# Software-pipelining the ScalarE and VectorE work of the shared-expert loop in the routing phase

A Trainium2 kernel in raw Bass, reviewed for correctness before it was run.

## The reference

~~~python
import numpy as np
import jax
import jax.numpy as jnp
def _softmax(x, axis=-1):
    return jax.nn.softmax(x, axis=axis)
def _gelu(x):
    return jax.nn.gelu(x, approximate=True)
def _silu(x):
    return jax.nn.silu(x)
def _sigmoid(x):
    return jax.nn.sigmoid(x)
def _layernorm(x, axis=-1, eps=1e-05):
    m = jnp.mean(x, axis=axis, keepdims=True)
    v = jnp.var(x, axis=axis, keepdims=True)
    return (x - m) / jnp.sqrt(v + eps)
def _scatter_add(tgt, idx, src, axis=0):
    return tgt.at[idx].add(src)
def _segment_sum(src, seg, n):
    return jax.ops.segment_sum(src, seg, n)
kernel_name = 'mk_macaron_d1_jaxref_r4_ee4b0e'
def setup_inputs(seed: int=0):
    np.random.seed(seed)
    _w = jnp.asarray
    def _L0_attn_setup():
        import jax, jax.numpy as jnp
        import numpy as np
        D_MODEL = 256
        N_HEADS = 16
        KEY_DIM = D_MODEL // 2
        VAL_DIM = D_MODEL
        HEAD_QK = KEY_DIM // N_HEADS
        HEAD_V = VAL_DIM // N_HEADS
        PROJ_LR = 32
        GATE_LR = 64
        EPS = 1e-05
        key = jax.random.key(seed)
        ks = jax.random.split(key, 16)
        s = 0.02
        B, T = (4, 256)
        return {'x': jax.random.normal(ks[0], (B, T, D_MODEL), jnp.float32), 'mu_x': jax.random.normal(ks[1], (D_MODEL,), jnp.float32) * s, 'W_x1': jax.random.normal(ks[2], (D_MODEL, 5 * PROJ_LR), jnp.float32) * s, 'W_x2': jax.random.normal(ks[3], (D_MODEL, 5, PROJ_LR), jnp.float32) * s, 'x_bias': jax.random.normal(ks[4], (5, D_MODEL), jnp.float32) * s, 'W_r': jax.random.normal(ks[5], (D_MODEL, KEY_DIM), jnp.float32) * s, 'W_w1': jax.random.normal(ks[6], (D_MODEL, GATE_LR), jnp.float32) * s, 'W_w2': jax.random.normal(ks[7], (GATE_LR, KEY_DIM), jnp.float32) * s, 'b_w2': jax.random.normal(ks[8], (KEY_DIM,), jnp.float32) * s, 'W_k': jax.random.normal(ks[9], (D_MODEL, KEY_DIM), jnp.float32) * s, 'W_v': jax.random.normal(ks[10], (D_MODEL, VAL_DIM), jnp.float32) * s, 'W_g': jax.random.normal(ks[11], (D_MODEL, VAL_DIM), jnp.float32) * s, 'u': jax.random.normal(ks[12], (N_HEADS, HEAD_QK), jnp.float32) * s, 'gn_w': jnp.ones((VAL_DIM,), jnp.float32), 'gn_b': jnp.zeros((VAL_DIM,), jnp.float32), 'W_o': jax.random.normal(ks[13], (VAL_DIM, D_MODEL), jnp.float32) * s}
    _L0_attn_in = _L0_attn_setup()
    def _L0_ffn_setup():
        import jax, jax.numpy as jnp
        import numpy as np
        S, B, D = (256, 2, 256)
        E, TOPK = (15, 3)
        F = 256
        FS = 512
        def _uinit(k, shape, out_dim):
            std = out_dim ** (-0.5)
            return jax.random.uniform(k, shape, jnp.float32, -std, std)
        key = jax.random.key(seed)
        ks = jax.random.split(key, 10)
        return {'x': jax.random.normal(ks[0], (S, B, D), jnp.float32), 'gate_w': jax.random.normal(ks[1], (E, D), jnp.float32) * D ** (-0.5), 'fc1_w': _uinit(ks[2], (E, 2 * F, D), 2 * F), 'fc1_b': _uinit(ks[3], (E, 2 * F), 2 * F), 'geglu_mult': jnp.ones((E, F), jnp.float32), 'fc2_w': _uinit(ks[4], (E, D, F), D), 'fc2_b': _uinit(ks[5], (E, D), D), 's_fc1_w': _uinit(ks[6], (2 * FS, D), 2 * FS), 's_fc1_b': _uinit(ks[7], (2 * FS,), 2 * FS), 's_geglu_mult': jnp.ones((FS,), jnp.float32), 's_fc2_w': _uinit(ks[8], (D, FS), D), 's_fc2_b': _uinit(ks[9], (D,), D)}
    _L0_ffn_in = _L0_ffn_setup()
    _d = {'L0_attn_x': _L0_attn_in['x'], 'L0_attn_mu_x': _L0_attn_in['mu_x'], 'L0_attn_W_x1': _L0_attn_in['W_x1'], 'L0_attn_W_x2': _L0_attn_in['W_x2'], 'L0_attn_x_bias': _L0_attn_in['x_bias'], 'L0_attn_W_r': _L0_attn_in['W_r'], 'L0_attn_W_w1': _L0_attn_in['W_w1'], 'L0_attn_W_w2': _L0_attn_in['W_w2'], 'L0_attn_b_w2': _L0_attn_in['b_w2'], 'L0_attn_W_k': _L0_attn_in['W_k'], 'L0_attn_W_v': _L0_attn_in['W_v'], 'L0_attn_W_g': _L0_attn_in['W_g'], 'L0_attn_u': _L0_attn_in['u'], 'L0_attn_gn_w': _L0_attn_in['gn_w'], 'L0_attn_gn_b': _L0_attn_in['gn_b'], 'L0_attn_W_o': _L0_attn_in['W_o'], 'L0_ffn_gate_w': _L0_ffn_in['gate_w'], 'L0_ffn_fc1_w': _L0_ffn_in['fc1_w'], 'L0_ffn_fc1_b': _L0_ffn_in['fc1_b'], 'L0_ffn_geglu_mult': _L0_ffn_in['geglu_mult'], 'L0_ffn_fc2_w': _L0_ffn_in['fc2_w'], 'L0_ffn_fc2_b': _L0_ffn_in['fc2_b'], 'L0_ffn_s_fc1_w': _L0_ffn_in['s_fc1_w'], 'L0_ffn_s_fc1_b': _L0_ffn_in['s_fc1_b'], 'L0_ffn_s_geglu_mult': _L0_ffn_in['s_geglu_mult'], 'L0_ffn_s_fc2_w': _L0_ffn_in['s_fc2_w'], 'L0_ffn_s_fc2_b': _L0_ffn_in['s_fc2_b']}
    _x0 = _d['L0_attn_x']
    _d['L0_attn_x'] = jax.random.normal(jax.random.fold_in(jax.random.key(seed), 1), (1, 4096, 256), dtype=_x0.dtype)
    del _x0
    return _d
def reference(L0_attn_x, L0_attn_mu_x, L0_attn_W_x1, L0_attn_W_x2, L0_attn_x_bias, L0_attn_W_r, L0_attn_W_w1, L0_attn_W_w2, L0_attn_b_w2, L0_attn_W_k, L0_attn_W_v, L0_attn_W_g, L0_attn_u, L0_attn_gn_w, L0_attn_gn_b, L0_attn_W_o, L0_ffn_gate_w, L0_ffn_fc1_w, L0_ffn_fc1_b, L0_ffn_geglu_mult, L0_ffn_fc2_w, L0_ffn_fc2_b, L0_ffn_s_fc1_w, L0_ffn_s_fc1_b, L0_ffn_s_geglu_mult, L0_ffn_s_fc2_w, L0_ffn_s_fc2_b):
    def _L0_attn_ref(x, mu_x, W_x1, W_x2, x_bias, W_r, W_w1, W_w2, b_w2, W_k, W_v, W_g, u, gn_w, gn_b, W_o):
        import jax, jax.numpy as jnp
        import numpy as np
        D_MODEL = 256
        N_HEADS = 16
        KEY_DIM = D_MODEL // 2
        VAL_DIM = D_MODEL
        HEAD_QK = KEY_DIM // N_HEADS
        HEAD_V = VAL_DIM // N_HEADS
        PROJ_LR = 32
        GATE_LR = 64
        EPS = 1e-05
        B, T, D = x.shape
        shifted = jnp.pad(x, ((0, 0), (1, 0), (0, 0)))[:, :T]
        delta = shifted - x
        low = jnp.tanh((x + delta * mu_x) @ W_x1).reshape(B, T, 5, PROJ_LR)
        mus = jnp.einsum('blnr,dnr->blnd', low, W_x2) + x_bias
        xr, xw, xk, xv, xg = [x + delta * mus[:, :, i] for i in range(5)]
        r = (xr @ W_r).reshape(B, T, N_HEADS, HEAD_QK)
        w = (jnp.tanh(xw @ W_w1) @ W_w2 + b_w2).reshape(B, T, N_HEADS, HEAD_QK)
        k = (xk @ W_k).reshape(B, T, N_HEADS, HEAD_QK)
        v = (xv @ W_v).reshape(B, T, N_HEADS, HEAD_V)
        g = xg @ W_g
        w = -jnp.exp(w)
        def step(S, inp):
            r_t, k_t, v_t, w_t = inp
            o_t = jnp.einsum('bhk,bhkv->bhv', r_t, S) + jnp.einsum('bhk,hk,bhk,bhv->bhv', r_t, u, k_t, v_t)
            S = jnp.exp(w_t)[..., None] * S + k_t[..., :, None] * v_t[..., None, :]
            return (S, o_t)
        S0 = jnp.zeros((B, N_HEADS, HEAD_QK, HEAD_V), x.dtype)
        xs = tuple((jnp.moveaxis(t, 1, 0) for t in (r, k, v, w)))
        _, o = jax.lax.scan(step, S0, xs)
        o = jnp.moveaxis(o, 0, 1)
        mean = o.mean(-1, keepdims=True)
        var = o.var(-1, keepdims=True)
        o = ((o - mean) * jax.lax.rsqrt(var + EPS)).reshape(B, T, VAL_DIM)
        o = (o * gn_w + gn_b) * (g * jax.nn.sigmoid(g))
        return o @ W_o
    def _L0_ffn_ref(x, gate_w, fc1_w, fc1_b, geglu_mult, fc2_w, fc2_b, s_fc1_w, s_fc1_b, s_geglu_mult, s_fc2_w, s_fc2_b):
        import jax, jax.numpy as jnp
        import numpy as np
        S, B, D = (256, 2, 256)
        E, TOPK = (15, 3)
        F = 256
        FS = 512
        def _uinit(k, shape, out_dim):
            std = out_dim ** (-0.5)
            return jax.random.uniform(k, shape, jnp.float32, -std, std)
        s, b, d = x.shape
        xt = x.reshape(-1, d)
        T = xt.shape[0]
        logits = xt @ gate_w.T
        scores = jax.nn.softmax(logits, axis=-1)
        topk_w, topk_idx = jax.lax.top_k(scores, TOPK)
        topk_w = topk_w / (jnp.sum(topk_w, axis=-1, keepdims=True) + 1e-20)
        comb = jnp.zeros((T, E), xt.dtype).at[jnp.arange(T)[:, None], topk_idx].add(topk_w)
        h = jnp.einsum('td,efd->etf', xt, fc1_w) + fc1_b[:, None, :]
        xh, g = (h[..., :F], h[..., F:])
        a = jax.nn.gelu(g, approximate=False) * xh * geglu_mult[:, None, :]
        yexp = jnp.einsum('etf,edf->etd', a, fc2_w) + fc2_b[:, None, :]
        y = jnp.einsum('etd,te->td', yexp, comb)
        hs = xt @ s_fc1_w.T + s_fc1_b
        xs, gs = (hs[..., :FS], hs[..., FS:])
        as_ = jax.nn.gelu(gs, approximate=False) * xs * s_geglu_mult
        ys = as_ @ s_fc2_w.T + s_fc2_b
        return (y + ys).reshape(s, b, d)
    x = L0_attn_x
    x = x + 0.5 * _L0_ffn_ref(_layernorm(x, axis=-1), L0_ffn_gate_w, L0_ffn_fc1_w, L0_ffn_fc1_b, L0_ffn_geglu_mult, L0_ffn_fc2_w, L0_ffn_fc2_b, L0_ffn_s_fc1_w, L0_ffn_s_fc1_b, L0_ffn_s_geglu_mult, L0_ffn_s_fc2_w, L0_ffn_s_fc2_b)
    x = x + _L0_attn_ref(_layernorm(x, axis=-1), L0_attn_mu_x, L0_attn_W_x1, L0_attn_W_x2, L0_attn_x_bias, L0_attn_W_r, L0_attn_W_w1, L0_attn_W_w2, L0_attn_b_w2, L0_attn_W_k, L0_attn_W_v, L0_attn_W_g, L0_attn_u, L0_attn_gn_w, L0_attn_gn_b, L0_attn_W_o)
    x = x + 0.5 * _L0_ffn_ref(_layernorm(x, axis=-1), L0_ffn_gate_w, L0_ffn_fc1_w, L0_ffn_fc1_b, L0_ffn_geglu_mult, L0_ffn_fc2_w, L0_ffn_fc2_b, L0_ffn_s_fc1_w, L0_ffn_s_fc1_b, L0_ffn_s_geglu_mult, L0_ffn_s_fc2_w, L0_ffn_s_fc2_b)
    return x
_drawn_inputs = setup_inputs
def setup_inputs(seed=0):
    import zlib
    import numpy as np
    out = dict(_drawn_inputs(seed))
    spreads = {'L0_attn_gn_w': (1.0, 0.6),
     'L0_attn_gn_b': (0.0, 0.8),
     'L0_ffn_geglu_mult': (1.0, 0.6),
     'L0_ffn_s_geglu_mult': (1.0, 0.6)}
    factors = {'L0_attn_mu_x': 8.0,
     'L0_attn_W_x1': 7.526,
     'L0_attn_W_x2': 7.593,
     'L0_attn_x_bias': 8.0,
     'L0_attn_W_w1': 8.0,
     'L0_attn_W_w2': 8.0,
     'L0_attn_b_w2': 42.102,
     'L0_attn_u': 8.0,
     'L0_ffn_fc1_b': 8.0,
     'L0_ffn_s_fc1_b': 8.0}
    for name, (base, spread) in spreads.items():
        noise = np.random.default_rng([zlib.crc32(name.encode()), seed]).standard_normal(out[name].shape)
        drawn = base * np.exp(spread * noise) if base else spread * noise
        out[name] = jnp.asarray(drawn.astype(out[name].dtype))
    for name, factor in factors.items():
        out[name] = (out[name] * factor).astype(out[name].dtype)
    return out
~~~

## The kernel before

This version passed the check below.

Parts that the change does not touch are left out, as marked.

~~~python
import concourse.bass as bass
from concourse import mybir
from contextlib import ExitStack, contextmanager
FP32 = mybir.dt.float32
BF16 = mybir.dt.bfloat16
FP32R = mybir.dt.float32r
I32 = mybir.dt.int32
U32 = mybir.dt.uint32
ALU = mybir.AluOpType
ACT = mybir.ActivationFunctionType
AX = mybir.AxisListType.X
P = 128
T = 4096
D = 256
KD = D // P
E = 15
TOPK = 3
F = 256
KF = F // P
FS = 512
KFS = FS // P
H = 16
DK = 8
DV = 16
LR = 32
GL = 64
EPS = 1e-5
NT = T // P
C = 512
NC = T // C
TC = C // P
NB = T * TOPK // P + E
NB += -NB % 4
NQ = NB // 4
W1 = KD * 2 * F + 2 * KF
NBIAS = E * D + D
B2, BS2 = 0, E * D
MIX_R, MIX_W, MIX_K, MIX_V, MIX_G = range(5)
# ... lines 39 to 60 left out
def macaron_kernel(nc, x, mu_x, W_x1, W_x2, x_biasT, W_r, W_w1, W_w2, b_w2, W_k, W_v, W_g, u, gn_w, gn_b,
# ... lines 62 to 65 left out
    with ctx:
        def dram(name, shape, dt):
            return nc.dram_tensor(name, shape, dt, kind="Internal").ap()
        def sb(name, shape, dt=FP32, scope=ctx):
            return scope.enter_context(nc.sbuf_tensor(name, shape, dt))
        def ps(name, shape, dt=FP32, scope=ctx):
            return scope.enter_context(nc.psum_tensor(name, shape, dt))
        def sem(name):
            in_use.append(nc.alloc_semaphore(name=name))
# ... lines 75 to 98 left out
        s_fill = nc.alloc_semaphore(name="fill")
        turn_experts = sb("turn_experts", [1, NQ], I32)
        def phase_norm():
# ... lines 102 to 109 left out
            with ExitStack() as sc:
# ... lines 111 to 135 left out
                def _(sp):
# ... lines 137 to 164 left out
                    for p in range(2):
                        sp.wait_ge(s_xnout[p], 16 * (NC // 2))
                @block.gpsimd
                def _(pool):
# ... lines 169 to 189 left out
                def _(dve):
# ... lines 191 to 195 left out
                    def turn(h, p, c, prev):
# ... lines 197 to 208 left out
                        for j in range(TC):
                            last = dve.tensor_scalar(xn[p][:, j, :], xin[:, bass.ds(c * TC + j, 1), :], mv[p][:, j, 0:1],
                                                     rs[p][:, j:j + 1], ALU.subtract, ALU.mult)
                        last.then_inc(s_norm, 1)
                        if prev:
# ... lines 214 to 216 left out
                    for n in range(3):
                        if n:
                            ch.link(dve.tensor_tensor(braw[:, :], braw[:, :], bpart[:, n - 1, :], ALU.subtract))
                        dve.tensor_copy(bpart[:, n, :], braw[:, :]).then_inc(s_bpart, 1)
                        dve.wait_ge(s_bpart, n + 1)
                    turn(0, 1, 1, (0, 0))
                    with dve.Fori(1, NC // 2) as h, ch.turns(h - 1, NC // 2 - 1, 2 * 2):
                        turn(h, 0, 2 * h, (h - 1, 1))
                        turn(h, 1, 2 * h + 1, (h, 0))
                    take(NC // 2 - 1, 1)
                @block.scalar
                def _(act):
                    def take(h, p):
# ... lines 230 to 232 left out
                        after(act, s_lg, c - 1)
                        act.activation(xT[p][:, :, :], psT[p][:, :, :], ACT.Copy).then_inc(s_xT, 1)
                        act.wait_ge(s_xT, c + 1)
                        act.dma_start(xnT_v[:, :, bass.ds(c * C, C)], xT[p][:, :, :]).then_inc(s_xTout[p], 16)
                    def turn(h, p, c, prev):
# ... lines 238 to 246 left out
                    for p in range(2):
                        act.wait_ge(s_xTout[p], 16 * (NC // 2))
                    act.wait_ge(s_dummy, 16 * 3)
                @block.tensor
                def _(pe):
                    pe.wait_ge(s_ident, 2)
                    pe.wait_ge(s_gate, 17)
                    def take(h, p):
                        c = 2 * h + p
                        pe.wait_ge(s_xT, c + 1)
                        after(pe, s_lgsb, c - 1)
                        for j in range(TC):
# ... lines 259 to 262 left out
                    def turn(h, p, c, prev):
                        if prev:
                            take(*prev)
                        pe.wait_ge(s_norm, c + 1)
                        after(pe, s_xT, c - 1)
                        for k in range(KD):
                            for j in range(TC):
# ... lines 270 to 273 left out
        def phase_experts(tag, x_src):
            with ExitStack() as we:
                w1 = sb(f"{tag}_w1", [P, E * W1], scope=we)
                w2 = sb(f"{tag}_w2", [P, E * KF * D], scope=we)
                route(tag, x_src, w1, w2)
                experts(tag, w1, w2)
        def route(tag, x_src, w1, w2):
            def s(n):
                return sem(f"{tag}r_{n}")
            s_w, s_gm, s_ws, s_ws2, s_iota, s_idx, s_fold, s_wfold = (
                s(n) for n in ("w", "gm", "ws", "ws2", "iota", "idx", "fold", "wfold"))
            s_xT = [s(f"xT{p}") for p in range(2)]
            s_xr = [s(f"xr{p}") for p in range(2)]
            s_out = [s(f"out{p}") for p in range(2)]
            s_dve, s_hot, s_rank, s_exp, s_soft, s_pos, s_scat = (
                s(n) for n in ("dve", "hot", "rank", "exp", "soft", "pos", "scat"))
            s_h, s_ge, s_a, s_y, s_acc, s_zeroed, s_whi, s_wlo, s_xhi, s_xlo, s_ahi, s_alo = (
                s(n) for n in ("h", "ge", "a", "y", "acc", "zeroed", "whi", "wlo", "xhi", "xlo", "ahi", "alo"))
            s_w1, s_routed = (s(n) for n in ("w1", "routed"))
            with ExitStack() as sc:
                def small(n, shape, dt=FP32):
                    return sb(f"{tag}_{n}", shape, dt, scope=sc)
                ws1 = w2[:, 0:KD * 2 * FS].rearrange("p (k f) -> p k f", k=KD)
                ws2 = w2[:, KD * 2 * FS:KD * 2 * FS + KFS * D].rearrange("p (k d) -> p k d", k=KFS)
                def table(at, *shape):
                    n = 1
# ... lines 300 to 308 left out
                ws1s = small("ws1s", [P, 2, KD, 2 * FS], FP32R)
                ws2s = small("ws2s", [P, 2, KFS, D], FP32R)
                xTs = [small(f"xTs{p}", [P, 2, KD, C], FP32R) for p in range(2)]
                aTs = [small(f"aTs{p}", [P, 2, KFS, C], FP32R) for p in range(2)]
                gms = small("gms", [P, KFS])
                gm = small("gm", [P, E * KF])
                bs1 = small("bs1", [P, 2 * KFS])
                rows = small("rows", [P, TOPK, NT, 2])
                xT = [small(f"xT{p}", [P, KD, C]) for p in range(2)]
                xr = [small(f"xr{p}", [P, TC, D]) for p in range(2)]
                ge = small("ge", [P, 2, C])
                aT = [small(f"aT{q}", [P, C]) for q in range(2)]
                ph = [ps(f"{tag}_ph{q}", [P, 2, C], scope=sc) for q in range(2)]
                py = ps(f"{tag}_py", [P, TC, D], scope=sc)
# ... lines 323 to 350 left out
                def _(sp):
                    def load(h, p):
                        c = 2 * h + p
                        after(sp, s_xlo, c - 1)
                        sp.dma_start(xT[p][:, :, :], xnT_v[:, :, bass.ds(c * C, C)]).then_inc(s_xT[p], 16)
                        after(sp, s_out[p], 16 * h)
                        sp.dma_start(xr[p][:, :, :], x_v[:, bass.ds(c * TC, TC), :]).then_inc(s_xr[p], 16)
# ... lines 358 to 366 left out
                    for e in range(E):
                        sp.dma_start(w2_e[:, e], fc2_wT[e].rearrange("(k p) d -> p k d", p=P)).then_inc(s_w, 16)
                    with sp.Fori(1, NC // 2) as h:
                        for p in range(2):
                            load(h, p)
                    sp.wait_ge(s_w, 16 * E)
                @block.gpsimd
                def _(pool):
# ... lines 375 to 380 left out
                    pool.wait_ge(s_idx, 1)
                    pool.wait_ge(s_fill, 16 if tag == "m1" else 32)
                    pool.wait_ge(s_pos, 2)
                    for i in range(NT):
# ... lines 385 to 396 left out
                def _(dve):
# ... lines 398 to 414 left out
                    def fold():
                        dve.wait_ge(s_ws2, 32)
                        for k in range(KFS):
                            last = dve.tensor_scalar(ws2[:, k, :], ws2[:, k, :], gms[:, k:k + 1], None, ALU.mult)
                        ch.link(last)
                        dve.tensor_copy(ws2s[:, 0, :, :], ws2[:, :, :]).then_inc(s_fold, 1)
                        dve.wait_ge(s_fold, 1)
                        dve.tensor_tensor(ws2s[:, 1, :, :], ws2[:, :, :], ws2s[:, 0, :, :].bitcast(FP32),
                                          ALU.subtract).then_inc(s_fold, 1)
                    def soften():
                        ch.link(dve.memset(keep[:, :, :], 1.0))
                        ch.link(dve.memset(keep[:, :, 0:1], 0.0))
                        ch.link(dve.memset(one_e[:, :], 1.0))
                        dve.tensor_tensor(etop[:, :, :], top[:, :, 0:TOPK].rearrange("p i j -> p j i"),
                                          bcast(top[:, :, 0], 1, TOPK), ALU.subtract)
                        dve.wait_ge(s_hot, 1)
                        dve.tensor_tensor(tmp[:, :, :], logits[:, :, :], bcast(top[:, :, 0], 2, E),
                                          ALU.subtract).then_inc(s_soft, 1)
                    def count():
                        dve.wait_ge(s_rank, 1)
# ... lines 435 to 442 left out
                        ch.link(dve.tensor_tensor_scan(endb[:, :], one_e[:, :], nblk[:, :], 0.0, ALU.mult, ALU.add))
                        ch.link(dve.tensor_tensor(off[:, :], endb[:, :], nblk[:, :], ALU.subtract))
                        ch.link(dve.tensor_scalar(off[:, :], off[:, :], float(P), None, ALU.mult))
                        ch.link(dve.tensor_tensor(inc[:, :, :], inc[:, :, :], tot[:, :, :], ALU.subtract))
                        ch.link(dve.tensor_tensor(inc[:, :, :], inc[:, :, :], bcast(off[:, :], 2, NT), ALU.add))
                        ch.link(dve.tensor_tensor(tot[:, :, :], prank[:, :].rearrange("p (i e) -> p e i", e=E),
                                                  inc[:, :, :], ALU.add))
                    def place():
                        for j in range(TOPK):
                            ch.link(dve.tensor_tensor(inc[:, :, :], hot[:, j, :, :].rearrange("p i e -> p e i"),
                                                      tot[:, :, :], ALU.mult))
                            ch.link(dve.tensor_reduce(posf[:, j, :], inc[:, :, :].rearrange("p e i -> p i e"), AX, ALU.add))
                        ch.link(dve.tensor_copy(posi[:, :, :], posf[:, :, :]))
                        dve.tensor_scalar(spot[:, :, :], posi[:, :, :], P - 1, None, ALU.bitwise_and)
                        ch.link(dve.tensor_scalar(blk[:, :, :], posi[:, :, :], 7, None, ALU.arith_shift_right))
                        dve.scalar_tensor_tensor(pos[:, :, :], spot[:, :, :], float(NB), blk[:, :, :], ALU.mult,
                                                 ALU.add).then_inc(s_pos, 1)
                    def shares():
                        dve.wait_ge(s_exp, 2)
                        ch.link(dve.tensor_reduce(soft[:, :], tmp[:, :, :], AX, ALU.add))
                        ch.link(dve.reciprocal(soft[:, :], soft[:, :]))
                        ch.link(dve.tensor_tensor(etop[:, :, :], etop[:, :, :], bcast(soft[:, :], 1, TOPK), ALU.mult))
                        ch.link(dve.tensor_reduce(soft[:, :], etop[:, :, :].rearrange("p j i -> p i j"), AX, ALU.add))
                        ch.link(dve.tensor_scalar(soft[:, :], soft[:, :], 1e-20, None, ALU.add))
                        ch.link(dve.reciprocal(soft[:, :], soft[:, :]))
                        ch.link(dve.tensor_scalar(soft[:, :], soft[:, :], 0.5, None, ALU.mult))
                        dve.wait_ge(s_idx, 1)
                        dve.tensor_tensor(rows[:, :, :, 1], etop[:, :, :], bcast(soft[:, :], 1, TOPK),
                                          ALU.mult).then_inc(s_pos, 1)
                    def blocks():
                        ch.link(dve.tensor_tensor(past[:, :, :], bcast(iota_b[:, :], 2, E),
                                                  bcast(endb[0:1, :], 1, NB), ALU.is_ge))
                        ch.link(dve.memset(block_expert[:, :], 0.0))
                        ch.link(dve.tensor_reduce(block_expert[:, 1:1 + NB], past[:, :, :], AX, ALU.add))
                        ch.link(dve.tensor_scalar(block_expert[:, :], block_expert[:, :], float(E - 1), None, ALU.min))
                        ch.link(dve.memset(packed[:, :], 0.0))
                        for q in range(6):
                            ch.link(dve.scalar_tensor_tensor(packed[:, :], block_expert[:, q:q + NB - 3:4],
                                                             float(16 ** q), packed[:, :], ALU.mult, ALU.add))
                        dve.tensor_copy(turn_experts[:, :], packed[:, :]).then_inc(s_routed, 1)
                        dve.wait_ge(s_routed, 1)
                    def residual(h, p):
                        dve.wait_ge(s_y, 2 * h + p + 1)
                        dve.wait_ge(s_xr[p], 16 * h + 16)
                        dve.scalar_tensor_tensor(xr[p][:, :, :], py[:, :, :], 0.5, xr[p][:, :, :],
                                                 ALU.mult, ALU.add).then_inc(s_acc, 1)
                    def turn(h, p, between=()):
                        c = 2 * h + p
                        dve.wait_ge(s_xhi, c + 1)
                        dve.wait_ge(s_xT[p], 16 * h + 16)
                        after(dve, s_h, (c - 1) * KFS)
                        dve.tensor_tensor(xTs[p][:, 1, :, :], xT[p][:, :, :], xTs[p][:, 0, :, :].bitcast(FP32),
                                          ALU.subtract).then_inc(s_xlo, 1)
                        after(dve, s_y, c - 1)
                        for f in range(KFS):
                            dve.wait_ge(s_ge, c * KFS + f + 1)
                            dve.scalar_tensor_tensor(
                                aT[f % 2][:, :], ph[f % 2][:, 0, :], bs1[:, f:f + 1], ge[:, f % 2, :],
                                ALU.add, ALU.mult).then_inc(s_a, 1)
                            dve.wait_ge(s_ahi, c * KFS + f + 1)
                            dve.tensor_tensor(aTs[p][:, 1, f, :], aT[f % 2][:, :], aTs[p][:, 0, f, :].bitcast(FP32),
                                              ALU.subtract).then_inc(s_alo, 1)
                            if f < len(between):
                                between[f]()
                            if f == 1 and (p or not isinstance(h, int) or h):
                                residual(h if p else h - 1, 1 - p)
                    dve.wait_ge(s_ws, 32)
                    dve.wait_ge(s_whi, 1)
                    dve.tensor_tensor(ws1s[:, 1, :, :], ws1[:, :, :], ws1s[:, 0, :, :].bitcast(FP32),
                                      ALU.subtract).then_inc(s_wlo, 1)
                    find()
                    turn(0, 0, (mark, fold, soften, count))
                    place()
                    turn(0, 1, (shares, blocks))
                    with dve.Fori(1, NC // 2) as h:
                        for p in range(2):
                            turn(h, p)
                    residual(NC // 2 - 1, 1)
                @block.scalar
                def _(act):
                    act.wait_ge(s_ws, 32)
                    act.activation(ws1s[:, 0, :, :], ws1[:, :, :], ACT.Copy).then_inc(s_whi, 1)
                    def store(h, p):
                        c = 2 * h + p
                        act.wait_ge(s_acc, c + 1)
                        act.dma_start(sum_v[:, bass.ds(c * TC, TC), :], xr[p][:, :, :]).then_inc(s_out[p], 16)
                    def turn(h, p):
                        c = 2 * h + p
                        act.wait_ge(s_xT[p], 16 * h + 16)
                        after(act, s_h, (c - 1) * KFS)
                        act.activation(xTs[p][:, 0, :, :], xT[p][:, :, :], ACT.Copy).then_inc(s_xhi, 1)
                        for f in range(KFS):
                            act.wait_ge(s_h, c * KFS + f + 1)
                            after(act, s_a, c * KFS + f - 1)
                            act.activation(ge[:, f % 2, :], ph[f % 2][:, 1, :], ACT.Gelu,
                                           bias=bs1[:, KFS + f:KFS + f + 1]).then_inc(s_ge, 1)
                            if f == 0:
                                after(act, s_y, c - 1)
                            act.wait_ge(s_a, c * KFS + f + 1)
                            act.activation(aTs[p][:, 0, f, :], aT[f % 2][:, :], ACT.Copy).then_inc(s_ahi, 1)
                        if p:
                            store(h, 0)
                        elif not isinstance(h, int) or h:
                            store(h - 1, 1)
                    turn(0, 0)
                    act.wait_ge(s_soft, 1)
                    act.activation(tmp[:, :, :], tmp[:, :, :], ACT.Exp).then_inc(s_exp, 1)
                    act.activation(etop[:, :, :], etop[:, :, :], ACT.Exp).then_inc(s_exp, 1)
                    turn(0, 1)
                    act.wait_ge(s_routed, 1)
                    act.dma_start(w1_e[:, :, KD * 2 * F:W1], fc1_bT[:, :, :]).then_inc(s_w1, 16)
                    for e in range(E):
                        act.dma_start(w1_e[:, e, 0:KD * 2 * F].rearrange("p (k f) -> p k f", k=KD),
                                      fc1_wT[e].rearrange("(k p) f -> p k f", p=P)).then_inc(s_w1, 16)
                    act.dma_start(sums_dram[1][0:T, :].rearrange("(n p) d -> p n d", p=P),
                                  bcast(zero[:, :], 1, NT)).then_inc(s_zeroed, 16)
                    with act.Fori(1, NC // 2) as h:
                        for p in range(2):
                            turn(h, p)
                    store(NC // 2 - 1, 1)
                    for p in range(2):
                        act.wait_ge(s_out[p], 8 * NC)
                    act.wait_ge(s_zeroed, 16)
                    act.wait_ge(s_w1, 16 * E + 16)
                @block.tensor
                def _(pe):
                    def ranks():
                        pe.wait_ge(s_hot, 1)
                        pe.matmul(prank[:, :], tri[:, :], many[:, :, :].rearrange("p i e -> p (i e)"), start=True,
                                  stop=True)
                        pe.matmul(ptot[:, :], ones[:, :], many[:, :, :].rearrange("p i e -> p (i e)"), start=True,
                                  stop=True).then_inc(s_rank, 1)
                    def products(dst, left, right, steps, start=True):
                        terms = [(i, j, n) for n in range(steps) for i, j in ((0, 0), (0, 1), (1, 0))]
                        for t, (i, j, n) in enumerate(terms):
                            last = pe.matmul(dst, left(i, n), right(j, n), start=start and t == 0,
                                             stop=t == len(terms) - 1)
                        return last
                    def fc1(c, p, f):
                        after(pe, s_a, c * KFS + f - 1)
                        for side in range(2):
                            lo = side * FS + f * P
                            last = products(ph[f % 2][:, side, :], lambda i, k: ws1s[:, i, k, lo:lo + P],
                                            lambda j, k: xTs[p][:, j, k, :], KD)
                        last.then_inc(s_h, 1)
                    def fc2(c, p):
                        pe.wait_ge(s_alo, (c + 1) * KFS)
                        after(pe, s_acc, c)
                        for t in range(TC):
                            pe.matmul(py[:, t, :], ones3[:, :], bias[:, BS2:NBIAS], start=True, stop=False)
                            last = products(py[:, t, :], lambda i, f: aTs[p][:, i, f, t * P:(t + 1) * P],
                                            lambda j, f: ws2s[:, j, f, :], KFS, start=False)
                        last.then_inc(s_y, 1)
                    def turn(h, p):
                        c = 2 * h + p
                        pe.wait_ge(s_xlo, c + 1)
                        for f in range(KFS):
                            fc1(c, p, f)
                            if f == 1 and (p or not isinstance(h, int) or h):
                                fc2(c - 1, 1 - p)
                            if f == 2 and isinstance(h, int) and not p:
                                ranks()
                    pe.wait_ge(s_wlo, 1)
                    turn(0, 0)
                    pe.wait_ge(s_fold, 2)
                    turn(0, 1)
                    with pe.Fori(1, NC // 2) as h:
                        for p in range(2):
                            turn(h, p)
                    fc2(NC - 1, 1)
        def experts(tag, w1, w2):
            def s(n):
                return sem(f"{tag}e_{n}")
            s_in = [s(f"in{q}") for q in range(4)]
            s_add = [s(f"add{q}") for q in range(2)]
            s_rows, s_dve, s_gidx, s_tr, s_xT, s_w1, s_h, s_ge, s_a, s_y, s_ysb, s_meta, s_pad = (
                s(n) for n in ("rows", "dve", "gidx", "tr", "xT", "w1", "h", "ge", "a", "y", "ysb", "meta", "pad"))
            with ExitStack() as sc:
                rows = sb(f"{tag}_erows", [P, NB, 2], scope=sc)
                idx = sb(f"{tag}_eidx", [P, NB], I32, scope=sc)
# ... lines 623 to 629 left out
                ge = [sb(f"{tag}_ege{p}", [P, KF, P], scope=sc) for p in range(2)]
                aT = [sb(f"{tag}_eaT{p}", [P, KF, P], scope=sc) for p in range(2)]
                apad = sb(f"{tag}_eapad", [P, 2], scope=sc)
                vpad = sb(f"{tag}_evpad", [P, 8], scope=sc)
# ... lines 634 to 644 left out
                def turns(eng, turn):
                    turn(0, True, False)
                    with eng.Fori(1, NQ - 1) as h:
                        turn(h, False, False)
                    turn(NQ - 1, False, True)
                @block.sync
                def _(sp):
                    sp.dma_start(rows[:, :, :], rows_v).then_inc(s_rows, 16)
                @block.gpsimd
                def _(pool):
# ... lines 655 to 673 left out
                    def turn(h, first, last):
                        for q in range(4):
                            b = 4 * h + q
                            if not last or q < 1:
                                gather(*at(h, q, 3))
                                padding(8 * h + 2 * q - 1)
                                fetch(*at(h, q, 3))
                            if not first or q >= 1:
                                add(*at(h, q, -1))
                                padding(8 * h + (q if last else 2 * q))
                                scatter(*at(h, q, -1))
                    for q in range(3):
# ... lines 686 to 693 left out
                def _(act):
                    def copy_w(h, q, e):
                        b = 4 * h + q
                        after(act, s_h, b - 1)
                        after(act, s_a, b - 1)
                        act.activation(apad[:, q % 2:q % 2 + 1], eps[:, :], ACT.Copy)
                        act.activation(w1s[q % 2][:, :], w1[:, bass.ds(e * W1, W1)], ACT.Copy).then_inc(s_w1, 1)
                    def copy_x(h, q):
                        b = 4 * h + q
                        act.wait_ge(s_tr, b + 1)
                        act.activation(xT[q % 2][:, :, :], pT[q % 2][:, :, :], ACT.Copy).then_inc(s_xT, 1)
                    def gelu(h, q):
                        b = 4 * h + q
                        act.wait_ge(s_h, b + 1)
                        for f in range(KF):
                            last = act.activation(ge[q % 2][:, f, :], ph[q % 2][:, KF + f, :], ACT.Gelu,
                                                  bias=w1s[q % 2][:, b1 + KF + f:b1 + KF + f + 1])
                        last.then_inc(s_ge, 1)
                    def turn(h, first, last):
                        es = experts_of(act, h, range(0 if first else 1, 4 if last else 5))
                        if first:
                            copy_w(0, 0, es[0])
                            copy_x(0, 0)
                        for q in range(4):
                            if not last or q < 3:
                                copy_w(*at(h, q, 1), es[q + 1])
                                copy_x(*at(h, q, 1))
# ... lines 721 to 723 left out
                def _(dve):
# ... lines 725 to 738 left out
                    def product(h, q):
                        b = 4 * h + q
                        dve.wait_ge(s_ge, b + 1)
                        after(dve, s_y, b - 1)
                        for f in range(KF):
                            last = dve.scalar_tensor_tensor(aT[q % 2][:, f, :], ph[q % 2][:, f, :],
                                                            w1s[q % 2][:, b1 + f:b1 + f + 1], ge[q % 2][:, f, :],
                                                            ALU.add, ALU.mult)
                        last.then_inc(s_a, 1)
                    def scale(h, q):
                        b = 4 * h + q
                        dve.wait_ge(s_y, b + 1)
                        dve.wait_ge(s_meta, b + 1)
                        dve.tensor_scalar(y[q][:, :], py[q % 2][:, :], share[q][:, 0:1], None,
                                          ALU.mult).then_inc(s_ysb, 1)
                    def turn(h, first, last):
                        for q in range(4):
                            if not last or q < 1:
                                stage(*at(h, q, 3))
                            meta(h, q)
                            product(h, q)
                            if not first or q >= 1:
                                scale(*at(h, q, -1))
                    for q in range(3):
# ... lines 763 to 766 left out
                def _(pe):
                    def turn_x(h, q):
                        b = 4 * h + q
                        pe.wait_ge(s_in[q], 16 * h + 16)
                        after(pe, s_xT, b - 1)
                        for k in range(KD):
                            last = pe.transpose(pT[q % 2][:, k, :], xn[q][:, k * P:(k + 1) * P], ident[:, :])
                        last.then_inc(s_tr, 1)
                    def fc1(h, q):
                        b = 4 * h + q
                        pe.wait_ge(s_w1, b + 1)
                        pe.wait_ge(s_xT, b + 1)
                        for f in (2, 3, 0, 1):
                            for k in range(KD):
                                last = pe.matmul(ph[q % 2][:, f, :],
                                                 w1s[q % 2][:, k * 2 * F + f * P:k * 2 * F + (f + 1) * P],
                                                 xT[q % 2][:, k, :], start=k == 0, stop=k == KD - 1)
                        last.then_inc(s_h, 1)
                    def fc2(h, q, e):
                        b = 4 * h + q
                        pe.wait_ge(s_a, b + 1)
                        after(pe, s_ysb, b - 1)
                        pe.matmul(py[q % 2][:, :], ones3[:, :], bias[:, bass.ds(e * D + B2, D)], start=True, stop=False)
                        for k in range(KF):
                            last = pe.matmul(py[q % 2][:, :], aT[q % 2][:, k, :],
                                             w2[:, bass.ds(e * (KF * D) + k * D, D)],
                                             start=False, stop=k == KF - 1)
                        last.then_inc(s_y, 1)
                    def turn(h, first, last):
                        es = experts_of(pe, h, range(0 if first else -1, 4 if last else 3))
                        for q in range(4):
                            if not last or q < 3:
                                turn_x(*at(h, q, 1))
                            fc1(h, q)
                            if not first or q >= 1:
                                fc2(*at(h, q, -1), es[q - 1])
                        if last:
# ... lines 804 to 806 left out
        def phase_attention():
# ... lines 808 to 812 left out
            S = {n: sem(f"t_{n}") for n in names}
            with ExitStack() as sc:
# ... lines 815 to 828 left out
                HS = P - H
# ... lines 830 to 887 left out
                def iterations(eng, body, ch=None, per_turn=0):
                    for it in (-1, 0, 1):
                        body(it, it % 2, True, True, it >= 0, it >= 1)
                    with eng.Fori(1, NC // 2 - 1) as h, ExitStack() as counted:
                        if ch:
                            counted.enter_context(ch.turns(h - 1, NC // 2 - 2, per_turn))
# ... lines 894 to 898 left out
                def _(sp):
# ... lines 900 to 944 left out
                    iterations(sp, body)
                    sp.wait_ge(S["o_x1"], 16 * NC)
                    for n in ("o_x2", "o_xn", "o_xnT"):
                        sp.wait_ge(S[n], 16 * NC)
                @block.gpsimd
                def _(pool):
# ... lines 951 to 1019 left out
                def _(dve):
                    dve.wait_ge(S["w"], 16 * 16)
                    dve.wait_ge(S["cst"], 7)
                    LINKS = 12
# ... lines 1024 to 1044 left out
                    def body(it, par, has_l, has_a, has_b, has_c):
# ... lines 1046 to 1078 left out
                        def centre():
                            dve.tensor_tensor(o_h, o_h, bcast(gs[:, :], 2, DV), ALU.subtract).then_inc(S["oc"], 1)
                        def variance():
                            dve.wait_ge(S["sq"], c + 1)
# ... lines 1083 to 1133 left out
                def _(act):
# ... lines 1135 to 1148 left out
                    def body(it, par, has_l, has_a, has_b, has_c):
                        a, c = it + 1, it - 1
                        pa = 1 - par
                        def repeat(t, v, src):
                            after(act, S["spread"], 16 * t + v - 3)
                            act.activation(rep[v % 4][:, :, :].rearrange("p i (h k) -> p i h k", k=DK),
                                           bcast(src[:, :, v:D:DV], 3, DK), ACT.Copy).then_inc(S["rep"], 1)
                        for v in range(16):
                            if has_b and v < 13:
# ... lines 1158 to 1160 left out
                            if has_a and v == 0:
                                after(act, S["xi"], 10 * a)
                                act.activation(yT[:, :, 0:1], yT[:, :, C:C + 1], ACT.Copy).then_inc(S["yc"], 1)
                                act.wait_ge(S["tr"], a + 1)
                                act.wait_ge(S["yc"], a + 1)
                                act.activation(yT[:, :, 1:C + 1], psX[:, :, :], ACT.Copy).then_inc(S["yT"], 1)
                            if has_a and v == 2:
                                act.preload_act_table(ACT.Tanh)
# ... lines 1169 to 1175 left out
                            if has_a and v == 5:
                                act.wait_ge(S["rps"], a + 1)
                                after(act, S["P"], 16 * (a - 1))
                                act.activation(rT[pa][:, :], psX[:, 0, :], ACT.Copy).then_inc(S["rT"], 1)
                            if has_c and v == 5:
                                act.preload_act_table(ACT.Sqrt)
# ... lines 1182 to 1184 left out
                            if has_a and v == 6:
                                act.wait_ge(S["kps"], a + 1)
                                after(act, S["kv"], 16 * (a - 1))
                                act.activation(kT[pa][:, :], psX[:, 1, :], ACT.Copy).then_inc(S["kT"], 1)
                            if has_a and v == 7:
                                act.wait_ge(S["vps"], a + 1)
                                after(act, S["bo"], a - 1)
                                act.activation(vs[pa][:, :, :], psX_tok, ACT.Copy).then_inc(S["v"], 1)
                                act.wait_ge(S["v"], a + 1)
                            if has_a and v == 8:
# ... lines 1195 to 1203 left out
                            if has_c and v == 10:
                                act.wait_ge(S["ztr"], c + 1)
                                after(act, S["o_xnT"], 16 * c)
                                act.activation(zT[:, :, :], psX[:, :, :], ACT.Copy).then_inc(S["zT"], 1)
                            if has_l and v == 10:
                                act.preload_act_table(ACT.Sqrt)
# ... lines 1210 to 1224 left out
                            if has_c and v == 14:
                                act.wait_ge(S["ntr"], c + 1)
                                act.activation(zT[:, :, :], psX[:, :, :], ACT.Copy).then_inc(S["nT"], 1)
                    norm_1(0)
                    iterations(act, body)
# ... lines 1230 to 1361 left out
        def phase_out():
# ... lines 1363 to 1365 left out
            with ExitStack() as sc:
# ... lines 1367 to 1383 left out
                def _(act):
# ... lines 1385 to 1389 left out
                    for p in range(2):
                        act.wait_ge(s_out[p], 8 * NC)
                @block.vector
                def _(dve):
# ... lines 1394 to 1407 left out
def kernel(**inputs):
# ... lines 1409 to 1428 left out
    for name, v in lay.items():
        v = _np.ascontiguousarray(v)
        arrays[f"in_{name}"] = v
        args.append(nc.dram_tensor(f"in_{name}", v.shape, _mybir.dt.from_np(v.dtype), kind="ExternalInput").ap())
    res = nc.dram_tensor("out_x", (1, T, D), _mybir.dt.float32, kind="ExternalOutput").ap()
# ... lines 1434 to 1437 left out
~~~

## The change

The hi/lo splits of the activations and of the next chunk's input are moved off the critical path of the shared-expert MLP. Each `a_high`/`a_low` pair now runs one step behind its gelu and product. The split of chunk c+1's input is done in the middle of chunk c, so that TensorE finds its operands ready at each chunk boundary. The last pair of chunks is peeled from the ScalarE and VectorE loops because it has no successor to prefetch, and the final activation split is drained after it.

~~~diff
--- before.py
+++ after.py
@@ -485,39 +485,52 @@
                         dve.wait_ge(s_y, 2 * h + p + 1)
                         dve.wait_ge(s_xr[p], 16 * h + 16)
                         dve.scalar_tensor_tensor(xr[p][:, :, :], py[:, :, :], 0.5, xr[p][:, :, :],
                                                  ALU.mult, ALU.add).then_inc(s_acc, 1)
-                    def turn(h, p, between=()):
+                    def x_low(h, p):
                         c = 2 * h + p
+                        dve.wait_ge(s_xT[p], 16 * h + 16)
                         dve.wait_ge(s_xhi, c + 1)
-                        dve.wait_ge(s_xT[p], 16 * h + 16)
-                        after(dve, s_h, (c - 1) * KFS)
                         dve.tensor_tensor(xTs[p][:, 1, :, :], xT[p][:, :, :], xTs[p][:, 0, :, :].bitcast(FP32),
                                           ALU.subtract).then_inc(s_xlo, 1)
+                    def a_low(h, p, f):
+                        dve.wait_ge(s_ahi, (2 * h + p) * KFS + f + 1)
+                        dve.tensor_tensor(aTs[p][:, 1, f, :], aT[f % 2][:, :], aTs[p][:, 0, f, :].bitcast(FP32),
+                                          ALU.subtract).then_inc(s_alo, 1)
+                    def turn(h, p, between=(), last=False):
+                        c = 2 * h + p
                         after(dve, s_y, c - 1)
                         for f in range(KFS):
                             dve.wait_ge(s_ge, c * KFS + f + 1)
+                            after(dve, s_alo, c * KFS + f - 1)
                             dve.scalar_tensor_tensor(
                                 aT[f % 2][:, :], ph[f % 2][:, 0, :], bs1[:, f:f + 1], ge[:, f % 2, :],
                                 ALU.add, ALU.mult).then_inc(s_a, 1)
-                            dve.wait_ge(s_ahi, c * KFS + f + 1)
-                            dve.tensor_tensor(aTs[p][:, 1, f, :], aT[f % 2][:, :], aTs[p][:, 0, f, :].bitcast(FP32),
-                                              ALU.subtract).then_inc(s_alo, 1)
+                            if f:
+                                a_low(h, p, f - 1)
+                            elif p or not isinstance(h, int) or h:
+                                a_low(h if p else h - 1, 1 - p, KFS - 1)
                             if f < len(between):
                                 between[f]()
-                            if f == 1 and (p or not isinstance(h, int) or h):
+                            if f == 1 and not last:
+                                x_low(h + p, 1 - p)
+                            if f == 2 and (p or not isinstance(h, int) or h):
                                 residual(h if p else h - 1, 1 - p)
                     dve.wait_ge(s_ws, 32)
                     dve.wait_ge(s_whi, 1)
                     dve.tensor_tensor(ws1s[:, 1, :, :], ws1[:, :, :], ws1s[:, 0, :, :].bitcast(FP32),
                                       ALU.subtract).then_inc(s_wlo, 1)
+                    x_low(0, 0)
                     find()
                     turn(0, 0, (mark, fold, soften, count))
                     place()
                     turn(0, 1, (shares, blocks))
-                    with dve.Fori(1, NC // 2) as h:
+                    with dve.Fori(1, NC // 2 - 1) as h:
                         for p in range(2):
                             turn(h, p)
+                    for p in range(2):
+                        turn(NC // 2 - 1, p, last=p == 1)
+                    a_low(NC // 2 - 1, 1, KFS - 1)
                     residual(NC // 2 - 1, 1)
                 @block.scalar
                 def _(act):
                     act.wait_ge(s_ws, 32)
@@ -525,26 +538,37 @@
                     def store(h, p):
                         c = 2 * h + p
                         act.wait_ge(s_acc, c + 1)
                         act.dma_start(sum_v[:, bass.ds(c * TC, TC), :], xr[p][:, :, :]).then_inc(s_out[p], 16)
-                    def turn(h, p):
+                    def x_high(h, p):
                         c = 2 * h + p
                         act.wait_ge(s_xT[p], 16 * h + 16)
                         after(act, s_h, (c - 1) * KFS)
                         act.activation(xTs[p][:, 0, :, :], xT[p][:, :, :], ACT.Copy).then_inc(s_xhi, 1)
+                    def a_high(h, p, f):
+                        c = 2 * h + p
+                        if f == 0:
+                            after(act, s_y, c - 1)
+                        act.wait_ge(s_a, c * KFS + f + 1)
+                        act.activation(aTs[p][:, 0, f, :], aT[f % 2][:, :], ACT.Copy).then_inc(s_ahi, 1)
+                    def turn(h, p, last=False):
+                        c = 2 * h + p
                         for f in range(KFS):
                             act.wait_ge(s_h, c * KFS + f + 1)
                             after(act, s_a, c * KFS + f - 1)
                             act.activation(ge[:, f % 2, :], ph[f % 2][:, 1, :], ACT.Gelu,
                                            bias=bs1[:, KFS + f:KFS + f + 1]).then_inc(s_ge, 1)
-                            if f == 0:
-                                after(act, s_y, c - 1)
-                            act.wait_ge(s_a, c * KFS + f + 1)
-                            act.activation(aTs[p][:, 0, f, :], aT[f % 2][:, :], ACT.Copy).then_inc(s_ahi, 1)
+                            if f:
+                                a_high(h, p, f - 1)
+                            elif p or not isinstance(h, int) or h:
+                                a_high(h if p else h - 1, 1 - p, KFS - 1)
+                            if f == 1 and not last:
+                                x_high(h + p, 1 - p)
                         if p:
                             store(h, 0)
                         elif not isinstance(h, int) or h:
                             store(h - 1, 1)
+                    x_high(0, 0)
                     turn(0, 0)
                     act.wait_ge(s_soft, 1)
                     act.activation(tmp[:, :, :], tmp[:, :, :], ACT.Exp).then_inc(s_exp, 1)
                     act.activation(etop[:, :, :], etop[:, :, :], ACT.Exp).then_inc(s_exp, 1)
@@ -555,11 +579,14 @@
                         act.dma_start(w1_e[:, e, 0:KD * 2 * F].rearrange("p (k f) -> p k f", k=KD),
                                       fc1_wT[e].rearrange("(k p) f -> p k f", p=P)).then_inc(s_w1, 16)
                     act.dma_start(sums_dram[1][0:T, :].rearrange("(n p) d -> p n d", p=P),
                                   bcast(zero[:, :], 1, NT)).then_inc(s_zeroed, 16)
-                    with act.Fori(1, NC // 2) as h:
+                    with act.Fori(1, NC // 2 - 1) as h:
                         for p in range(2):
                             turn(h, p)
+                    for p in range(2):
+                        turn(NC // 2 - 1, p, last=p == 1)
+                    a_high(NC // 2 - 1, 1, KFS - 1)
                     store(NC // 2 - 1, 1)
                     for p in range(2):
                         act.wait_ge(s_out[p], 8 * NC)
                     act.wait_ge(s_zeroed, 16)
~~~

## The check

The check is the build for the chip, then a run in the instruction-level simulator with its race detector on. The run must end, and the outputs must be finite and agree with the reference within bounds. The ways it can end:

A. it passes
B. a data race: two accesses to the same memory (SBUF, PSUM or DRAM) that nothing orders, a PSUM bank conflict among them
C. a semaphore race: a wait that different increments can meet, or an increment or clear that is not ordered with a wait and can change what the wait sees
D. deadlock or hang: instructions wait on each other for ever, whether the build finds the cycle, the simulator stops, or the run times out
E. NaN or inf turns up in an output or on the way
F. wrong values: finite, but they differ from the reference by more than the check allows
G. a read of memory that was never written or still holds another tile's data, or an access out of bounds
H. the build refuses the kernel: no space, an operand or instruction that the hardware rules do not allow, or a check of the builder such as low-precision accumulation
I. the chip stops the program with an error

## The review, before the run

Constants: NC = 8 and KFS = 4. Chunk c = 2h+p uses `xT[p]`, `xTs[p]` and `aTs[p]`; step f uses `ph`, `ge` and `aT` at `f % 2`.

**Trip counts.** VectorE and ScalarE run h = 0 explicitly, h = 1..2 in `Fori(1, NC // 2 - 1)`, and h = 3 peeled. TensorE keeps `Fori(1, NC // 2)`. `x_high`/`x_low` run once for chunk 0, then from turns 0..6 through `(h + p, 1 - p)`. That gives chunks 1..7, so 8 increments against TensorE's last `s_xlo` wait of 8. `a_high`/`a_low` give 3 in turn 0, 4 in each of turns 1..7, and 1 drained: 32, which matches `(c + 1) * KFS` at c = 7.

**aT.** The product of (c,f) overwrites what `a_high` and `a_low` of (c,f-2) read. The new `after(dve, s_alo, c * KFS + f - 1)` is exactly that `a_low`, and it had waited on `s_ahi`. Across chunks, f=0 needs 4c-1, issued in the previous turn. f=1 needs 4c, issued at f=0 of this turn. Safe.

**ge and ph.** Gelu and `fc1` still wait on `s_a` at 4c+f-1, which is the product two steps back. The deferred splits never touch `ph`. ScalarE and VectorE read its two sides in different PSUM banks.

**aTs.** `a_high(c,0)` keeps `after(act, s_y, c - 1)`. VectorE waits for the same count at the top of its turn. `a_low(c-1,3)` inside turn c writes the other parity, whose previous `fc2` was already waited for. Safe.

**xTs.** `x_low` drops its direct wait on `s_h`. It waits `s_xhi >= c+1`, and `x_high` increments that only after `(c - 1) * KFS` on `s_h`, so the order holds transitively. The overwrite of the high half is also ordered after the older `x_low`, because TensorE's `fc1` waited on `s_xlo`.

**xT, xr and DMA counts.** The next load on one `s_xT[p]` is issued only after `x_low` of its previous chunk, so one load is in flight per semaphore. The `residual` move to f=2 keeps its `s_y` and `s_xr` waits. The store still follows `s_acc`.

**Deadlock, steady state.** TensorE's `fc2(c-1)` follows `fc1(c,1)` and needs `s_alo` 4c. That comes from VectorE turn c, f=0, after a product that needs only `fc1(c,0)`. Its `s_ahi` 4c comes from ScalarE after gelu(c,0), which needs the same. `residual(c-1)` waits `s_y >= c` after the f=2 product, and `fc1(c,2)` already follows that `fc2`. `x_high(c+1)` waits for a load behind `xr(c)`, which needs store(c-2). ScalarE issued that store at the end of turn c-1. No cycle.

**Startup, the least trusted place.** In turn(0,1), ScalarE now waits at f=1 for the chunk-2 load. SP issues that load after the `w2_e` loads, whose preceding waits are not shown. `ws1` and `ws2` alias `w2`, so waits on `s_wlo` and `s_fold` are expected; `fold` ran in turn(0,0). Even a wait on `s_routed` closes: `blocks()` needs `a_low(1,0)`, whose `a_high` precedes `x_high` on ScalarE, and `blocks()` precedes `x_low` on VectorE. `shares` needs `s_exp`, issued before turn(0,1). A hidden wait on something later, such as the first store, would hang.

`ranks` still gets `s_hot` from `mark` at f=0. `count` gets `s_rank` at f=3 before `fc1(0,3)` matters to nobody else. The order of `ch.link` calls is unchanged. The `w1_e` loads still follow `s_routed`.

**End.** `a_high(3,1,3)` waits `s_a` 32, then `a_low`, `fc2(7)`, `residual` and `store` follow in that order.

**Numerics, dtypes, shapes.** The operations and operands are unchanged; only their order moves. No new tensors are allocated. Expressions in `h + 1` resemble the existing `h - 1` uses.

Chances: A 87%, B 4%, C 1%, D 4%, E 0.5%, F 1.5%, G 0.5%, H 1%, I 0.5%.

Forecast: A

## The result

The version passed the check.

## An earlier try

An earlier version of this change failed with a data race:

~~~text
RaceCondition: Single-core race (core 0)
WRITE(m1_aT1) without proper synchronization with prior op READ(m1_aT1) which is DVE instruction #264, but this WRITE is only synchronized with DVE instructions through #261.
Prior Instruction I-1199 : DVE TensorTensor wait:S[m1r_ahi]>=6 out=[dt.float32r@m1_aTs1_set+2560:[[4096, 128], [1, 512]]] in=[dt.float32@m1_aT1_set:[[512, 128], [1, 512]], dt.float32@m1_aTs1_set+512:[[4096, 128], [1, 512]]] op=AluOpType.subtract  update:S[m1r_alo]++1
Current Instruction I-1204 : DVE TensorScalarPtr wait:S[m1r_ge]>=8 out=[dt.float32@m1_aT1_set:[[512, 128], [1, 512]]] in=[dt.float32@m1_ph1_set:[[1024, 128], [1, 512]], dt.float32@m1_bs1_set+3:[[8, 128], [1, 1]], dt.float32@m1_ge_set+512:[[1024, 128], [1, 512]]] op0=AluOpType.add reverse0=False op1=AluOpType.mult reverse1=False apply_transpose=False is_tensor_scalar_addr=False is_scalar_tensor_tensor=True is_tensor_tensor_scan=False negate_second_output=False  update:S[m1r_a]++1
~~~

From that version to this one:

~~~diff
--- before.py
+++ after.py
@@ -495,18 +495,19 @@
                     def a_low(h, p, f):
                         dve.wait_ge(s_ahi, (2 * h + p) * KFS + f + 1)
                         dve.tensor_tensor(aTs[p][:, 1, f, :], aT[f % 2][:, :], aTs[p][:, 0, f, :].bitcast(FP32),
                                           ALU.subtract).then_inc(s_alo, 1)
                     def turn(h, p, between=(), last=False):
                         c = 2 * h + p
                         after(dve, s_y, c - 1)
                         for f in range(KFS):
                             dve.wait_ge(s_ge, c * KFS + f + 1)
+                            after(dve, s_alo, c * KFS + f - 1)
                             dve.scalar_tensor_tensor(
                                 aT[f % 2][:, :], ph[f % 2][:, 0, :], bs1[:, f:f + 1], ge[:, f % 2, :],
                                 ALU.add, ALU.mult).then_inc(s_a, 1)
                             if f:
                                 a_low(h, p, f - 1)
                             elif p or not isinstance(h, int) or h:
                                 a_low(h if p else h - 1, 1 - p, KFS - 1)
                             if f < len(between):
                                 between[f]()
~~~

## Which parts matter

Each of these was run through the same check:

- the change without its part at lines 499 to 507 (from `dve.scalar_tensor_tensor(`) of the kernel before: deadlocked ("DeadlockException: Deadlock detected! / simulate(): machine quiescent with 17 timeline(s) still parked — deadlock: /   core 0 I-10975: parked on SemWait { wait: SyncWait { sync_type: semaphore, id: 113, ant_name: Some("m1r_out0"), wait_mode: sem_ge_reg, wait_value: None, wait_reg: Some("SP_tmp_626") }, receive_overhead_ns: 0 }")

## Why

**The `aT` buffers: the place the earlier try decides.** The product of step (c,f) overwrites `aT[f % 2]`. `a_high` and `a_low` of (c,f-2) read that buffer, and both now run one step later than before.

The ScalarE read is covered by `dve.wait_ge(s_ahi, (2 * h + p) * KFS + f + 1)` inside `a_low`. The VectorE read needs its own wait, which is `after(dve, s_alo, c * KFS + f - 1)`. The increment numbered 4c+f-1 is exactly `a_low` of (c,f-2).

The earlier try lacked this one line and raced on `m1_aT1`. In its report, the prior read waits `m1r_ahi` >= 6, which is 4·1+1+1: chunk 1, step 1. The write waits `m1r_ge` >= 8: chunk 1, step 3. The new wait there asks for 4+3-1 = 6, and the sixth `a_low` is that read.

**Why the kernel before needed no such wait.** There, VectorE issued product(f), `a_low`(f), product(f+1), and then waited for `a_high`(f+1). That `a_high` waits for product(f+1), which stands behind `a_low`(f). VectorE thus had proof of its own progress past `a_low`(f) before product(f+2).

After the deferral the order is product(f+1), `a_low`(f), product(f+2). The `s_ahi` wait, and the `s_ge` wait through `s_a`, prove only product(f). `a_low`(f) is left uncovered.

**Why the race showed first at chunk 1, step 3.** At the earlier steps a `between` helper or `place` follows the `a_low` in question. `fold` and `blocks` wait on VectorE's own increments. The others do so too if `ch.link` waits, though its body is left out.

At chunk 1, step 2, only `residual` follows. Counting back from #264 gives product(1,2), `x_low` of chunk 2, and the last copy of `blocks`. That copy is then #261, the number in the report, if waits take no numbers.

**`xTs` prefetch.** `x_high` keeps `after(act, s_h, (c - 1) * KFS)` with the c of the prefetched chunk, so all readers of that parity have finished. `x_low` inherits this through `dve.wait_ge(s_xhi, c + 1)`. One call before the first turn and seven from inside turns 0 to 6 give eight increments, which is the last value TensorE waits for.

**The run with lines 499 to 507 left out.** Read as also removing the `x_low` call at old line 507, it leaves only `x_low(0, 0)`.
- VectorE: `turn(0, 0)` reaches product(0,3), then waits `s_ahi` >= 4.
- ScalarE: `a_high(0,3)` stands in `turn(0, 1)`, behind gelu(1,0), which waits `s_h` >= 5.
- TensorE: that `fc1` stands behind `pe.wait_ge(s_xlo, c + 1)`, which waits for 2. No remaining `x_low` gives it.

So VectorE waits for ScalarE, ScalarE for TensorE, and TensorE for an increment that never comes. The parked wait on `m1r_out0` fits SP in `load(1, 0)`, waiting for the store of chunk 0 at the end of ScalarE's `turn(0, 1)`. That would make it a victim. Only this waiter is printed.

**Slips that would break it (not run).**
- Without the peeled last pair, `x_high` for a ninth chunk would wait `s_xT[0]` >= 80, while four loads give 64: a hang.
- Without the trailing `a_low`, `s_alo` would end at 31 and the last `fc2` would wait for 32.

The evidence does not settle whether any time was saved. Nor does it show the trailing calls or the peeling to be needed by a run of their own.

## On a chip

The Trainium skill's VectorE page reports stale same-engine read-after-write without a semaphore, but shows nothing for the write-after-read that the new `s_alo` wait guards, so whether the chip would fail without it is open. The concurrent ScalarE and VectorE reads of `ph` are clear of the PSUM page's collision rule if each 2 KiB side starts on a bank boundary, which the shape `[P, 2, C]` suggests. No chip run or timing is shown.

## The review in hindsight

The forecast was right. The deciding step was the `aT` paragraph, which named the two reads that the product overwrites and found the guard "exactly that `a_low`". It then checked f=0 and f=1 across the chunk boundary. The earlier try shows that this line is what separates pass from race.

The `s_xlo` count was equally useful: "8 increments against TensorE's last `s_xlo` wait of 8". On the reading above, the left-out part hangs because that count stops at one.

The place named as least trusted was the startup wait for the chunk-2 load, through SP waits that are left out. That was a fair choice on the text available, and the pass closed it.

Two small weaknesses remain. The review did not say why a wait between two VectorE instructions became necessary when the kernel before had none. The old proof went through `s_ahi` of the next step, and the deferral broke it. Also, the sentence about `count` and `s_rank` is garbled. The plain reason is that TensorE issues `ranks()` after `fc1(0,2)`, while `count` runs after product(0,3), so the increment of `s_rank` does not wait on `count`.

## What to carry to other kernels

When a read is deferred by one step in a software pipeline, recheck the next write to that buffer even if both sit on one engine. A wait through other engines may have ordered them only because of the old position. Write the guard as a count, and check which increment it names. Code at the first trips that waits on the engine's own increments can hide the gap, so trace a step where no such wait stands between the read and the write. When the producer of a prefetch moves, count its increments against the consumer's last wait.
